# A change to a kernel

A Trainium2 kernel in raw Bass. Each change is traced through the code before it is run; then its result is given, and at the end why.

## The inputs

From the reference program:

~~~python
kernel_name = 'mk_seq_postln_d1_jaxref_r4_b46bf4'
~~~

The reference program's inputs, by name, type and shape:

~~~text
L0_attn_x: float32 [2, 2048, 256]
L0_attn_w_qkv: float32 [768, 256]
L0_attn_w_o: float32 [256, 256]
L0_attn_ln1_g: float32 [256]
L0_attn_ln1_b: float32 [256]
L0_attn_ln2_g: float32 [256]
L0_attn_ln2_b: float32 [256]
L0_attn_mlp_w1: float32 [1024, 256]
L0_attn_mlp_b1: float32 [1024]
L0_attn_mlp_w2: float32 [256, 1024]
L0_attn_mlp_b2: float32 [256]
L0_ffn_wqkv: float32 [2, 256, 1536]
L0_ffn_q_scale: float32 [2, 64]
L0_ffn_k_scale: float32 [2, 64]
L0_ffn_wo: float32 [2, 512, 256]
L0_ffn_ln_g: float32 [2, 256]
L0_ffn_ln_b: float32 [2, 256]
L0_ffn_w1: float32 [2, 256, 1364]
L0_ffn_b1: float32 [2, 1364]
L0_ffn_w2: float32 [2, 682, 256]
L0_ffn_b2: float32 [2, 256]
~~~

## The kernel

This version passes the check below. Parts that the changes do not touch are left out, as marked.

~~~python
from contextlib import ExitStack
import concourse.bass as bass
import numpy as np
from concourse import mybir
F32 = mybir.dt.float32
F32R = mybir.dt.float32r
I32 = mybir.dt.int32
ALU = mybir.AluOpType
ACT = mybir.ActivationFunctionType
AX = mybir.AxisListType
P = 128
B, SEQ, D = 2, 2048, 256
TOK = B * SEQ
NCH = TOK // P
# ... lines 15 to 19 left out
LAYERS = 2
EPS = 1e-5
# ... lines 22 to 65 left out
def a_keys(n):
    before, now = (n - 1) % 3, n % 3
    lo, hi = min(before, now), max(before, now)
    return slice(lo, hi + 1, hi - lo), (0 if now == lo else 1)
# ... lines 70 to 74 left out
def b_chunk(n):
    return 0 <= n < NCH
def b_batch_first(n):
    return n % (NCH // B) == 0
def b_out(n):
    return {NCH - 4: 1, NCH - 3: 2, NCH - 1: 4}.get(n, 5)
def b_slot(n):
    return 1 + n % 3
def b_twice(n):
    return n % 3 == 2
def b_extras(layer, n):
    return layer * (NCH - B) + (n + 1) - (n // (NCH // B) + 1)
def b_rolls(layer, n):
    return layer * ((NCH + 1 - n % 3) // 3) + n // 3 + 1
def b_columns(n):
    return slice(0 if b_batch_first(n) else -1, P)
def b_projected(n, part):
    return [(1, 2, 5), (3, 4, 6)][n][part] if n < 2 else 3 * n + (2, 1, 3)[part]
def b_steps():
    return range(B_FIRST, B_LAST)
def build(nc, io):
    x_state = nc.dram_tensor("x_state", ((LAYERS + 1) * TOK, D), F32, kind="Internal").ap()
    x_state_sh = nc.dram_tensor("x_state_sh", ((LAYERS + 1) * (TOK + P), P), F32, kind="Internal").ap()
    x_extra = nc.dram_tensor("x_extra", (LAYERS * NCH, 8, P), F32, kind="Internal").ap()
# ... lines 99 to 101 left out
    with ctx:
        def sbuf(name, shape, dt=F32, at=ctx):
            return at.enter_context(nc.sbuf_tensor(name, shape, dt))
        def sem(name):
            return ctx.enter_context(nc.semaphore(name))
        psum = ctx.enter_context(nc.psum_tensor("psum", [P, 8, 512], F32))
        bank = [psum[:, i, :] for i in range(8)]
        work = bank[0:3]
        scores = bank[3:5]
        probs_t = bank[5:7]
        heads_out = bank[7]
# ... lines 113 to 115 left out
        ident = sbuf("ident", [P, P])
# ... lines 117 to 129 left out
        g_mv = sbuf("g_mv", [P, 4, 2])
        g_ve = sbuf("g_ve", [P, 4])
# ... lines 132 to 138 left out
        h_hi, h_lo = b_h_hi[:, 0, :], b_h_lo[:, 0, :]
# ... lines 140 to 145 left out
        head_t, a_o = rope_in[:, 2:4, :].rearrange("p a d -> p (a d)"), mask[:]
        b_ctx = ExitStack()
        v_tok = [sbuf(f"v_tok{i}", [P, 512], at=b_ctx) for i in range(3)]
# ... lines 149 to 156 stand in the diff
        b_inv_t = sbuf("b_inv_t", [P, 512], at=b_ctx)
        b_o = sbuf("b_o", [P, 512], at=b_ctx)
        b_o_hi, b_o_lo = sbuf("b_o_hi", [P, 512], F32R, b_ctx), sbuf("b_o_lo", [P, 512], F32R, b_ctx)
        qk = [g_h32, g_z[:].rearrange("p (a c) d -> p a (c d)", a=2)]
        q_t_hi, q_t_lo = [sbuf(f"q_t_{h}", [P, 4, P], F32R, b_ctx) for h in ("hi", "lo")]
        k_t_lo = sbuf("k_t_lo", [P, 4, 4, P], F32R, b_ctx)
        sbuf("b_space", [P, 2576], at=b_ctx)
        squares = [sbuf("q_sq", [P, 2, 512], at=b_ctx), sbuf("k_sq", [P, 2, 512], at=b_ctx)]
# ... lines 165 to 169 left out
        b_ctx.close()
# ... lines 171 to 173 left out
        stats = sbuf("stats", [P, 6], at=a_ctx)
        mean_var = sbuf("mean_var", [P, 2], at=a_ctx)
        var_eps = sbuf("var_eps", [P, 1], at=a_ctx)
        rstd = sbuf("rstd", [P, 1], at=a_ctx)
# ... lines 178 to 210 left out
        SA = sems("a", """load0 load1 load2 load3 res0 res1 store0 store1 params phase_set
            ln_step ln_rstd z_ready xt_ready h32_ready h_hi h_lo
            projected v_copied qk_hi qk_lo stack_t kt_copied qt_copied
            scores_ready max_ready exp_ready pt_ready pt_copied select_ready pv_done head_copied
            out_steps o_ready o_hi o_lo y_ready""")
# ... lines 216 to 224 stand in the diff
        MB = sems("mb", mlp_names)
        def mlp_behind(layer):
            return (MLP_A, MA) if layer == 0 else (MLP_B, MB)
# ... lines 228 to 237 left out
        def sp_attention_a(sp):
# ... lines 239 to 244 left out
            def store(n):
                sp.wait_ge(S["y_ready"], n + 1)
                sp.dma_start(x_mid[n * P:n * P + P, :], y_out[:, n % 2, :]).then_inc(S[f"store{n % 2}"], 16)
            load(0)
            sp.dma_start(ident[:], io["ident"]).then_inc(consts_loaded, 16)
# ... lines 250 to 252 left out
            sp.dma_start(not_yet[:], io["not_yet"]).then_inc(S["params"], 16)
# ... lines 254 to 261 left out
            for s in range(A_FIRST, A_LAST):
                if a_chunk(s - 2):
                    store(s - 2)
                if a_chunk(s):
                    load_residual(s)
                if a_chunk(s + 3) and a_chunk(s + 3 + U):
                    sp.wait_ge(S["z_ready"], s + 4)
                    load(s + 3 + U)
                if s == 2 * U + 8:
                    for i in range(2):
                        sp.wait_ge(S[f"store{i}"], 16 + 16 * U)
                    sp_mlp(sp, MLP_A, MA, None, opening=True)
            for i in range(2):
                sp.wait_ge(S[f"store{i}"], 16 + 16 * (NCH // 2))
        def sp_attention(sp, layer, opening=False):
# ... lines 277 to 286 left out
            def store(n):
                sp.wait_ge(S["y_ready"], g0 + n + 1)
                sp.dma_start(x_mid[n * P:n * P + P, :], y_out[:, n % 2, :]).then_inc(S[f"store{n % 2}"], 16)
                sp.dma_start(x_mid_sh[n * P + 1:n * P + 1 + P, :], y_out[:, n % 2, P:D]).then_inc(S[f"store{n % 2}"], 16)
            def roll_values(n):
                sp.wait_ge(S["v_copied"], g0 + n + 1)
                if n >= 2:
                    sp.wait_ge(S["pv_done"], 2 * (g0 + n - 1) + 2)
                src, dst = v_tok[n % 3], v_roll[n % 2]
# ... lines 296 to 309 stand in the diff
                    sp.dma_start(t[:, :, 0, :].bitcast(F32), t[:, :, b_slot(n), :].bitcast(F32)).then_inc(S["kt_twice"], 16)
            if opening:
                load(0)
                load(1)
                sp.dma_start(rope_scale[:].rearrange("p a d -> p (a d)"), io["rope_scale"][layer * P:layer * P + P, :]).then_inc(
                    S["params"], 16)
                load(2)
                load(3)
                return
            load_mlp_weights(sp, io["w_mlp_b"][layer * P:layer * P + P, :], layer + 2)
            for s in range(-1, B_LAST):
                if b_chunk(s + 5):
                    sp.wait_ge(S["rope_ready"], g0 + s + 2)
                    load(s + 5)
                if 0 <= s < NCH - 1:
# ... lines 325 to 335 stand in the diff
                    store(s - 2)
                if b_chunk(s):
                    load_residual(s)
# ... lines 339 to 342 left out
                if s == NCH - 3:
                    for i in range(2):
                        sp.wait_ge(S[f"store{i}"], 32 + layer * 32 * (NCH // 2) + 32 * U)
            for i in range(2):
                sp.wait_ge(S[f"store{i}"], 32 + (layer + 1) * 32 * (NCH // 2))
            sp.dma_start(x_mid_sh[SEQ:SEQ + 1, :], zero_row[0:1, 1, :]).then_inc(zero_rows_stored, 16)
        def sp_mlp(sp, c, S, layer, opening=False):
# ... lines 350 to 364 left out
            def store_sum(t_local, t):
                if c is MLP_B and layer + 1 < LAYERS:
                    sp.dma_start(token_rows(x_state, (layer + 1) * TOK + t_local * GT), g_new[:]).then_inc(S["store"], 16)
                    sp.dma_start(token_rows(x_state_sh, (layer + 1) * (TOK + P) + t_local * GT + 1, slice(0, P)),
                                 g_new[:, :, P:D]).then_inc(S["store"], 16)
            def store(t_local, t):
                sp.wait_ge(S["fin_ready"], t + 1)
                if c is MLP_A:
                    sp.dma_start(token_rows(x_state, t_local * GT), g_fin[:]).then_inc(S["store"], 16)
                    sp.dma_start(token_rows(x_state_sh, t_local * GT + 1, slice(0, P)), g_fin[:, :, P:D]).then_inc(S["store"], 16)
                    return
                sp.dma_start(token_rows(io["out"], t_local * GT), g_fin[:]).then_inc(S["out_store"], 16)
            base = 0 if layer is None else layer * NGRP
            if opening == "last":
                n = 32
                store(NGRP - 1, base + NGRP - 1)
                sp.wait_ge(S["store"], base * n + (n * NGRP + n))
                if c is MLP_B:
                    sp.wait_ge(S["out_store"], base * 16 + 16 * NGRP + 16)
# ... lines 384 to 386 left out
            if opening:
# ... lines 388 to 391 left out
                if c is MLP_A:
                    sp.dma_start(row_b2[:], io["b2_a"]).then_inc(S["params"], 16)
                else:
                    sp.dma_start(vec_b[:], io["vec_b"][layer * P:layer * P + P, :]).then_inc(S["params"], 16)
                    sp.dma_start(row_b2[:], io["b2_b"][layer * P:layer * P + P, :]).then_inc(S["params"], 16)
# ... lines 397 to 408 left out
            for t in range(NGRP):
# ... lines 410 to 414 left out
                if t == 3 and next_layer(layer) < LAYERS:
                    sp.wait_ge(S["store"], base * n + 2 * n)
# ... lines 417 to 421 left out
            if next_layer(layer) < LAYERS:
                sp.wait_ge(S["store"], base * n + n * NGRP)
                return
            else:
                for half in range(2):
                    sp.wait_ge(S["fin_ready"], base + NGRP + half)
                    sp.dma_start(token_rows(io["out"], (NGRP - 1) * GT + half * 2 * P, n=2 * P),
                                 g_fin[:, 2 * half:2 * half + 2, :]).then_inc(S["out_store"], 16)
            sp.wait_ge(S["out_store"], base * 16 + 16 * NGRP + 32)
        @block.sync
        def _(sp):
            for e in range(2):
                sp.sem_inc(SA[f"store{e}"], 16)
                sp.sem_inc(SB[f"store{e}"], 32)
            sp.sem_inc(MA["store"], 32)
            sp.sem_inc(MB["store"], 32)
            sp.sem_inc(MB["out_store"], 16)
# ... lines 439 to 449 left out
        def pe_attention_a(pe):
# ... lines 451 to 456 left out
            def transpose_z(m):
                pe.wait_ge(S["z_ready"], m + 1)
                if m > 0:
                    pe.wait_ge(S["h32_ready"], m)
                if a_chunk(m - 3):
                    pe.wait_ge(S["pt_copied"], 4 * (m - 3) + 3)
                for k in range(KD):
                    mm = nc.tensor.transpose(W2[:, k * P:k * P + P], z[:, k * P:k * P + P], ident[:])
                mm.then_inc(S["xt_ready"], 1)
# ... lines 466 to 470 left out
            def project_qk(n):
                if n == 0:
                    pe.wait_ge(wa_split, SPLIT)
                pe.wait_ge(S["h_hi"], n + 1)
                pe.wait_ge(S["h_lo"], n + 1)
# ... lines 476 to 502 left out
            def scores(n, r):
# ... lines 504 to 509 left out
                pair, now = a_keys(n)
# ... lines 511 to 548 left out
            def transpose_heads(n):
                pe.wait_ge(S["head_copied"], n + 1)
                pe.wait_ge(S["pt_copied"], min(4 * n + 6, 4 * NCH))
# ... lines 552 to 556 left out
            def transpose_o(n):
                pe.wait_ge(S["o_ready"], 2 * n + 2)
                pe.wait_ge(S["qt_copied"], 2 * min(n + 3, NCH))
                if n >= NCH - 2:
                    pe.wait_ge(MA["h32_ready"], KD)
# ... lines 562 to 564 left out
            def out_project(n):
                pe.wait_ge(S["o_hi"], n + 1)
                pe.wait_ge(S["o_lo"], n + 1)
                pe.wait_ge(S["pt_copied"], min(4 * n + 9, 4 * NCH))
# ... lines 569 to 606 left out
            pe.wait_ge(S["exp_ready"], 4 * NCH)
# ... lines 608 to 614 left out
        def pe_attention(pe, layer, opening=False):
# ... lines 616 to 623 left out
            def transpose_x(n):
# ... lines 625 to 629 left out
                if n == 3:
                    pe.wait_ge(S["h_lo"], g0 + 3)
# ... lines 632 to 636 left out
                for k in range(KD):
                    mm = nc.tensor.transpose(out[:, k * P:k * P + P], src[:, k * P:k * P + P], ident[:])
                mm.then_inc(S["xt_ready"], 1)
# ... lines 640 to 645 left out
            def project_q(n):
                if n == 0:
                    pe.wait_ge(wa_split, (layer + 2) * SPLIT)
                if n < 2:
                    pe.wait_ge(S["h_hi"], g0 + n + 1)
                    pe.wait_ge(S["h_lo"], g0 + n + 1)
# ... lines 652 to 654 left out
            def project_k(n):
                if n >= 2:
                    pe.wait_ge(S["h_hi"], g0 + n + 1)
                    pe.wait_ge(S["h_lo"], g0 + n + 1)
# ... lines 659 to 662 left out
            def project_v(n):
# ... lines 664 to 667 left out
                else:
                    pe.wait_ge(S["h_lo"], g0 + min(n + 2, NCH))
# ... lines 670 to 672 left out
            def transpose_rotated(n, i):
# ... lines 674 to 676 left out
                for t in range(4):
                    mm = nc.tensor.transpose(out[:, t * P:t * P + P], rot[i][:, t * P:t * P + P], ident[:])
                mm.then_inc(S["qk_t"], 1)
            def scores(n, r):
                i = 2 * (g0 + n) + r
                if r == 0:
                    pe.wait_ge(S["kt_copied"], g0 + n + 1)
                    pe.wait_ge(S["qt_copied"], g0 + n + 1)
                    if n > 0 and b_twice(n - 1):
                        pe.wait_ge(S["kt_twice"], 32 * (layer * (NCH // 3) + n // 3))
                if n > 0:
                    pe.wait_ge(S["pt_copied"], i - 1)
                if n > 2 and r == 0:
                    pe.wait_ge(S["y_ready"], g0 + n - 2)
                at = b_slot(n) if b_batch_first(n) else slice(b_slot(n) - 1, b_slot(n) + 1)
                for j in range(2):
                    t = 2 * r + j
                    outs = []
                    for b in range(2):
                        out = bank[4 + 2 * r + b][:, j * 256:j * 256 + 256].rearrange("p (a k) -> p a k", a=2)
                        outs.append(out[:, 1, :] if b_batch_first(n) else out)
# ... lines 698 to 702 left out
                mm.then_inc(S["scores_ready"], 1)
            def transpose_probs(n, r):
                i = 2 * (g0 + n) + r
                pe.wait_ge(S["exp_ready"], i + 1)
# ... lines 707 to 712 stand in the diff
                if r == 0:
                    pe.wait_ge(S["v_copied"], g0 + max(n + 1, 2))
                    if n > 0:
                        pe.wait_ge(S["o_scaled"], g0 + n)
# ... lines 717 to 723 stand in the diff
                    for of, probs_of in blocks:
                        for b in range(2):
                            rows, h = slice(64 * b, 64 * b + 64), 2 * t + b
# ... lines 727 to 729 left out
                mm.then_inc(S["pv_done"], 1)
            def spread_inverse(n):
# ... lines 732 to 737 left out
                for t in range(4):
                    mm = nc.tensor.transpose(W2[:, t * P:t * P + P], b_inv_wide[:, t * P:t * P + P], ident[:])
                mm.then_inc(S["inv_spread"], 1)
            def out_project(n):
# ... lines 742 to 745 left out
                elif n == NCH - 1:
                    pe.wait_ge(S["pt_copied"], 2 * (g0 + NCH) - 1)
                else:
                    pe.wait_ge(S["exp_ready"], 2 * (g0 + min(n + 2, NCH - 1)) + 1)
                pe.wait_ge(S["o_hi"], g0 + n + 1)
                pe.wait_ge(S["o_lo"], g0 + n + 1)
                for k in range(c.KO):
                    mm = product3(bank[b_out(n)][:, 0:D], b_o_hi[:, k * P:k * P + P], b_o_lo[:, k * P:k * P + P],
# ... lines 754 to 767 left out
            for s in b_steps():
# ... lines 769 to 775 left out
                if s == NCH + 1:
                    pe.wait_ge(S["pt_copied"], 2 * (g0 + NCH))
# ... lines 778 to 785 left out
                    project_q(s + 2)
                if b_chunk(s + 3) and s + 3 > 2:
                    transpose_x(s + 3)
                if s == 0:
# ... lines 790 to 795 stand in the diff
                    pe.wait_ge(S["kt_copied"], g0 + NCH)
                    pe.wait_ge(S["qt_copied"], g0 + NCH)
                    pe.wait_ge(S["y_ready"], g0 + NCH - 2)
                    pe_mlp(pe, MLP_B, MB, layer, opening="z")
# ... lines 800 to 813 left out
        def hidden_bank(c, f, part=0):
            return bank[c.TURNS[(2 * f + part if c.gated else f) % 6]]
        def z_bank(c, t, k):
            return bank[(c.FIRST_Z if t % NGRP == 0 else c.Z)[k]]
        B_LOWS = [("u_lo_dve", 1), ("u_lo_pool", 1), ("u_lo_dve", 2), ("u_lo_pool", 2), ("u_lo_pool", 3), ("u_lo_dve", 3)]
        def pe_mlp(pe, c, S, layer, opening=None):
# ... lines 820 to 823 left out
            y_banks = [[bank[i] for i in c.Y[0:2]], [bank[i] for i in c.Y[2:4]]]
            def transpose_z(t, banks):
                pe.wait_ge(S["z_ready"], t + 1)
                for k in range(KD):
                    for i in range(4):
                        mm = nc.tensor.transpose(bank[banks[k]][:, i * P:i * P + P], g_z[:, i, k * P:k * P + P], ident[:])
                mm.then_inc(S["xt_ready"], 1)
# ... lines 831 to 872 left out
            def group(t, more, steady=True, first=0):
                overlap = not more and next_layer(layer) < LAYERS
                if first == 0:
                    pe.wait_ge(S["h_hi"], t + 1)
                    pe.wait_ge(S["h_lo"], t + 1)
                    pe.wait_ge(S["h_lo_pool"], t + 1)
# ... lines 879 to 894 left out
            if opening is not None:
                if opening == 0:
                    pe.wait_ge(wm_split, SPLIT if layer is None else layer * SPLIT + 2 * SPLIT)
                    pe.wait_ge(S["h_hi"], base + 1)
                    pe.wait_ge(S["h_lo"], base + 1)
                    pe.wait_ge(S["h_lo_pool"], base + 1)
# ... lines 901 to 919 left out
        def split_low(eng, engine, raw, lo, hi, hi_done, done, cols, i, before):
            eng.wait_ge(hi_done, before * SPLIT + (i + 1))
            at = piece(cols, i)
            engine.tensor_tensor(lo[:, at], raw[:, at], hi[:, at].bitcast(F32), ALU.subtract).then_inc(done, 1)
        def dve_attention_a(v):
# ... lines 925 to 931 left out
            def layer_norm_stats(m):
                v.wait_ge(S[f"load{m % U}"], 16 * (m // U + 1))
                nc.vector.bn_stats(stats[:], x_of(m)).then_inc(S["ln_step"], 1)
                v.wait_ge(S["ln_step"], 3 * m + 1)
                nc.vector.bn_aggr(mean_var[:], stats[:]).then_inc(S["ln_step"], 1)
                v.wait_ge(S["ln_step"], 3 * m + 2)
                nc.vector.tensor_scalar_add(var_eps[:], mean_var[:, 1:2], EPS).then_inc(S["ln_step"], 1)
            def normalize(m):
                v.wait_ge(S["ln_rstd"], m + 1)
                if m > 0:
                    v.wait_ge(S["xt_ready"], m)
                nc.vector.tensor_scalar(z[:], x_of(m), mean_var[:, 0:1], rstd[:], ALU.subtract,
                                        ALU.mult).then_inc(S["z_ready"], 1)
            def gain_bias(m):
                if m == 0:
                    v.wait_ge(consts_loaded, 32)
                v.wait_ge(S["xt_ready"], m + 1)
                if m > 0:
                    v.wait_ge(S["h_lo"], m)
# ... lines 951 to 966 left out
            def maxima(i):
                n, r = a_round(i)
                s = psum[:, 4 + 2 * (i % 2):6 + 2 * (i % 2), :].rearrange("p b (j a k) -> p (b j) a k", j=2, a=2)
                now = a_keys(n)[1]
# ... lines 971 to 977 left out
                nc.vector.tensor_reduce(a_neg_max[:, n % 2, r, :], s[:, :, now, :], AX.X, ALU.min).then_inc(S["max_ready"], 1)
# ... lines 979 to 1028 left out
        def dve_attention(v, layer, opening=False):
# ... lines 1030 to 1033 left out
            def h_low(n):
                v.wait_ge(S["h_hi"], g0 + n + 1)
                nc.vector.tensor_tensor(b_h_lo[:, n % 2, :], W2[:, 0:D], b_h_hi[:, n % 2, :].bitcast(F32),
                                        ALU.subtract).then_inc(S["h_lo"], 1)
# ... lines 1038 to 1074 left out
            def maxima(n, r):
                i = 2 * (g0 + n) + r
                v.wait_ge(S["scores_ready"], i + 1)
                at = psum[:, 4 + 2 * r:6 + 2 * r, :].rearrange("p b (j k) -> p (b j) k", j=2)
                if b_batch_first(n):
                    nc.vector.copy_predicated(at[:, :, P:2 * P], not_yet[:].bitcast(I32).unsqueeze(1).to_broadcast([P, 4, P]),
                                              big[:].unsqueeze(2).to_broadcast([P, 4, P])).then_inc(S["max_ready"], 1)
                else:
                    nc.vector.copy_predicated(at[:, :, P + 1:2 * P],
                                              not_yet[:, 1:P].bitcast(I32).unsqueeze(1).to_broadcast([P, 4, P - 1]),
                                              at[:, :, 0:P - 1]).then_inc(S["max_ready"], 1)
                v.wait_ge(S["max_ready"], 2 * i + 1)
                nc.vector.tensor_reduce(neg_max[:, r, :], at[:, :, P + b_columns(n).start:2 * P], AX.X, ALU.min).then_inc(
                    S["max_ready"], 1)
            def invert_sums(n):
                v.wait_ge(S["exp_ready"], 2 * (g0 + n) + 2)
# ... lines 1091 to 1093 left out
            def scale_o(n):
                v.wait_ge(S["r_copied"], g0 + n + 1)
                v.wait_ge(S["pv_done"], 2 * (g0 + n) + 2)
# ... lines 1097 to 1104 left out
            def add_residual(n):
                v.wait_ge(S["wo_ready"], g0 + n + 1)
                v.wait_ge(S[f"res{n % 2}"], 16 * ((g0 + n) // 2 + 1))
                v.wait_ge(S[f"store{n % 2}"], 32 + 32 * ((g0 + n) // 2))
                nc.vector.tensor_tensor(y_out[:, n % 2, :], bank[b_out(n)][:, 0:D], x_res[:, n % 2, :], ALU.add).then_inc(S["y_ready"], 1)
            if opening == 1:
                v.wait_ge(S["h_hi"], g0 + 2)
                nc.vector.tensor_tensor(b_h_lo[:].rearrange("p n d -> p (n d)"), bank[mlp_behind(layer)[0].Z[0]][:],
                                        b_h_hi[:].rearrange("p n d -> p (n d)").bitcast(F32), ALU.subtract).then_inc(S["h_lo"], 2)
# ... lines 1114 to 1174 left out
        def rotate(engine, i, n, done):
            x = qk[i][:, n % 2, :].rearrange("p (h d) -> p h d", d=64)
            half = 32
            def table(a, lo, hi):
                return rope[:, a, lo:hi].unsqueeze(1).to_broadcast([P, 8, hi - lo])
# ... lines 1180 to 1187 left out
        def dve_mlp(v, c, S, layer, opening=None):
# ... lines 1189 to 1191 left out
                return g_in[slot][:, i, 0:2, :].rearrange("p a d -> p (a d)")
            def norm_stats(t, slot):
                v.wait_ge(S[f"load{slot}"], m_load_count(c, t, slot))
# ... lines 1195 to 1206 stand in the diff
                    ins = nc.vector.tensor_scalar(g_z[:, i, :], ln_in(slot, i), g_mv[:, i, 0:1],
                                                  g_rstd[:, i:i + 1], ALU.subtract, ALU.mult)
                ins.then_inc(S["z_ready"], 1)
            def gain_bias(t):
                v.wait_ge(S["xt_ready"], t + 1)
                for k in range(KD):
                    nc.vector.tensor_scalar(g_h32[:, k, :], z_bank(c, t, k)[:], vec[:, g0c + k:g0c + k + 1],
                                            vec[:, g0c + 2 + k:g0c + 3 + k], ALU.mult, ALU.add).then_inc(S["h32_ready"], 1)
            def h_low(t):
                v.wait_ge(S["h_hi"], t + 1)
                nc.vector.tensor_tensor(g_h_lo[:, 1, :], g_h32[:, 1, :], g_h_hi[:, 1, :].bitcast(F32),
                                        ALU.subtract).then_inc(S["h_lo"], 1)
# ... lines 1219 to 1238 left out
            def add_product(t, slot, half):
                if half == 0:
                    v.wait_ge(S["res_ready"], t + 1)
                    if c is MLP_B and next_layer(layer) < LAYERS:
                        v.wait_ge(S["store"], t * 32 + 32)
                v.wait_ge(S["y_ready"], t * 2 + (half + 1))
                for i in range(2 * half, 2 * half + 2):
                    y = bank[c.Y[i]]
# ... lines 1247 to 1253 left out
            def finish_stats(t, slot, at=slice(0, 4), more=0):
# ... lines 1255 to 1263 left out
                nc.vector.tensor_scalar_add(f_ve[:, at], f_mv[:, at, 1], EPS).then_inc(S["f_var"], 1)
            def finish(t, slot, at=slice(0, 4), more=0):
                if at.start == 0:
                    if c is MLP_A:
                        v.wait_ge(S["store"], t * 32 + 32)
                    else:
                        v.wait_ge(S["out_store"], t * 16 + 16)
# ... lines 1271 to 1323 left out
            if opening == 2:
                v.wait_ge(S["params"], 16 if layer is None else layer * 32 + 32)
# ... lines 1326 to 1350 left out
        def split_high(a, raw, hi, loaded, hi_done, cols, i, before):
            a.wait_ge(loaded, before * 16 + 16)
            at = piece(cols, i)
            nc.scalar.activation(hi[:, at], raw[:, at], ACT.Copy).then_inc(hi_done, 1)
        def act_attention_a(a):
            c, S = ATT_A, SA
            W0, W1, W2, O = bank[0], bank[1], bank[2], bank[3]
            def h_high(m):
                a.wait_ge(S["h32_ready"], m + 1)
                if m > 0:
                    a.wait_ge(S["projected"], 2 * m)
                nc.scalar.activation(h_hi, h32[:], ACT.Copy).then_inc(S["h_hi"], 1)
# ... lines 1363 to 1372 left out
            def copy_v(n):
                a.wait_ge(S["projected"], 2 * n + 2)
                if n >= VRING:
                    a.wait_ge(S["pv_done"], 4 * (n - VRING + 1) + 4)
                nc.scalar.activation(v_aug[:, n % VRING, :, 0:16], W1[:, 0:256].rearrange("p (h d) -> p h d", d=16),
                                     ACT.Copy).then_inc(S["v_copied"], 1)
            def copy_k_t(n, half):
                a.wait_ge(S["stack_t"], 4 * n + 2 * half + 1)
                if n >= 3:
                    a.wait_ge(S["scores_ready"], 4 * (n - 2) + 2 * half + 2)
                nc.scalar.activation(k_t[:, 4 * half:4 * half + 4, n % 3, :], W0[:].rearrange("p (t q) -> p t q", q=P),
                                     ACT.Copy).then_inc(S["kt_copied"], 1)
            def exponentials(i):
                n, r = a_round(i)
                a.wait_ge(S["max_ready"], 2 * i + 2)
                if i >= 2:
                    a.wait_ge(S["pt_ready"], i - 1)
                now = a_keys(n)[1]
                for k in range(4):
                    b, j = k // 2, k % 2
                    at = j * 256 + now * P
                    ins = nc.scalar.activation(a_probs[:, i % 2, k, :], bank[4 + 2 * (i % 2) + b][:, at:at + P], ACT.Exp,
                                               bias=a_neg_max[:, n % 2, r, k:k + 1], scale=-1.0)
                ins.then_inc(S["exp_ready"], 1)
            def copy_probs(i):
                r = i % 4
                a.wait_ge(S["pt_ready"], i + 1)
                if i >= 4:
                    a.wait_ge(S["pv_done"], i - 3)
                nc.scalar.activation(p_now[:, r, :, :].rearrange("p h q -> p (h q)"), W2[:], ACT.Copy).then_inc(S["pt_copied"], 1)
            def copy_heads(n):
                a.wait_ge(S["pv_done"], 4 * n + 4)
                if n > 0:
                    a.wait_ge(S["out_steps"], 3 * n - 2)
                nc.scalar.activation(head_t, O[:], ACT.Copy).then_inc(S["head_copied"], 1)
            def o_high(n):
# ... lines 1409 to 1411 left out
                nc.scalar.activation(a_o_hi, W1[:, 0:D], ACT.Copy).then_inc(S["o_hi"], 1)
# ... lines 1413 to 1440 left out
        def act_attention(a, layer, opening=False):
            c, S, g0 = ATT_B, SB, layer * NCH
            W0, W1, W2 = bank[0], bank[2], bank[1]
            early = [bank[i] for i in mlp_behind(layer)[0].Z]
            def h_high(n):
                a.wait_ge(S["xt_ready"], g0 + n + 1)
                a.wait_ge(S["projected"], 3 * g0 + b_projected(n - 2, 2))
                nc.scalar.activation(b_h_hi[:, n % 2, :], W2[:, 0:D], ACT.Copy).then_inc(S["h_hi"], 1)
            def copy_qk(n, i):
# ... lines 1450 to 1454 left out
                nc.scalar.activation(qk[i][:, n % 2, :], src[:], ACT.Copy)
                nc.scalar.activation(squares[i][:, n % 2, :], src[:], ACT.Square).then_inc(S[squared], 1)
            def copy_v(n):
                a.wait_ge(S["projected"], 3 * g0 + b_projected(n, 2))
                if n >= 3:
                    a.wait_ge(S["pv_done"], 2 * (g0 + n - 3) + 2)
                    a.wait_ge(S[f"roll{n % 3}"], 32 * b_rolls(layer, n - 3))
                nc.scalar.activation(v_tok[n % 3][:], (early[0], bank[3], W2)[min(n, 2)][:], ACT.Copy).then_inc(S["v_copied"], 1)
            def k_t_high(n):
                a.wait_ge(S["qk_t"], 2 * (g0 + n) + 1)
                if n >= 3:
                    a.wait_ge(S["scores_ready"], 2 * (g0 + n - 2) + 2)
                nc.scalar.activation(k_t_hi[:, :, b_slot(n), :], W1[:].rearrange("p (t q) -> p t q", q=P), ACT.Copy).then_inc(
                    S["kt_hi"], 1)
            def q_t_high(n):
                a.wait_ge(S["qk_t"], 2 * (g0 + n) + 2)
                if n >= 1:
                    a.wait_ge(S["scores_ready"], 2 * (g0 + n - 1) + 2)
                nc.scalar.activation(q_t_hi[:], W0[:].rearrange("p (t q) -> p t q", q=P), ACT.Copy).then_inc(S["qt_hi"], 1)
            def exponentials(n, r):
                i = 2 * (g0 + n) + r
# ... lines 1476 to 1483 stand in the diff
                        src = bank[4 + 2 * r + b][:, j * 256 + P + c0:j * 256 + 2 * P]
                        h = 4 * r + 2 * j + b
                        ins = nc.scalar.activation(b_probs[:, r, 2 * b + j, 1 + c0:1 + P], src, ACT.Exp,
                                                   bias=neg_max[:, r, 2 * b + j:2 * b + j + 1], scale=-1.0,
                                                   accum_out=row_sum[:, n % 2, h:h + 1])
                ins.then_inc(S["exp_ready"], 1)
            def copy_probs(n, r):
                i = 2 * (g0 + n) + r
                a.wait_ge(S["pt_ready"], i + 1)
                if n > 0:
# ... lines 1494 to 1499 stand in the diff
                    a.wait_ge(zero_rows_stored, layer * 32 + 16)
                if g0 + n > 0:
                    a.wait_ge(S["inv_spread"], g0 + n)
                nc.scalar.activation(b_inv_wide[:].rearrange("p (h d) -> p h d", d=64),
                                     b_inv[:].unsqueeze(2).to_broadcast([P, 8, 64]), ACT.Copy).then_inc(S["inv_wide"], 1)
            def copy_spread(n):
# ... lines 1506 to 1508 left out
                nc.scalar.activation(b_inv_t[:], W2[:], ACT.Copy).then_inc(S["r_copied"], 1)
            def o_high(n):
# ... lines 1511 to 1513 left out
                nc.scalar.activation(b_o_hi[:], b_o[:], ACT.Copy).then_inc(S["o_hi"], 1)
            if opening == 1:
                a.wait_ge(S["xt_ready"], g0 + 2)
                nc.scalar.activation(b_h_hi[:].rearrange("p n d -> p (n d)"), early[0][:], ACT.Copy).then_inc(S["h_hi"], 2)
# ... lines 1518 to 1529 left out
            for s in b_steps():
# ... lines 1531 to 1539 left out
                if b_chunk(s):
                    copy_probs(s, 0)
                if b_chunk(s + 2) and s + 2 > 1:
                    copy_qk(s + 2, 1)
# ... lines 1544 to 1549 stand in the diff
                    h_high(s + 3)
                if b_chunk(s + 1):
                    k_t_high(s + 1)
                    q_t_high(s + 1)
# ... lines 1554 to 1563 left out
        def act_mlp(a, c, S, layer, opening=False):
            vec, b0 = (vec_a, 8) if c is MLP_A else (vec_b, 10)
            def h_high(t):
                a.wait_ge(S["h32_ready"], t * KD + KD)
                nc.scalar.activation(g_h_hi[:], g_h32[:], ACT.Copy).then_inc(S["h_hi"], 1)
# ... lines 1569 to 1581 left out
            def high(t, f):
# ... lines 1583 to 1585 left out
                nc.scalar.activation(u_hi[0:r, f, :], src[f % RING][0:r, :], ACT.Copy).then_inc(S["u_hi"], 1)
# ... lines 1587 to 1614 left out
        def pool_attention_a(pool):
            S = SA
            def inverse_std(m):
                pool.wait_ge(S["ln_step"], 3 * m + 3)
                if m > 0:
                    pool.wait_ge(S["z_ready"], m)
                nc.gpsimd.tensor_tensor(rstd[:], var_eps[:], minus_half[:, 0:1], ALU.pow).then_inc(S["ln_rstd"], 1)
            def h_low(m):
                pool.wait_ge(S["h_hi"], m + 1)
                nc.gpsimd.tensor_tensor(h_lo, h32[:], h_hi.bitcast(F32), ALU.subtract).then_inc(S["h_lo"], 1)
            def select(i):
                r = i % 4
                pool.wait_ge(S["pt_copied"], i + 1)
                now, before = p_now[:, r, :, :], p_before[:, r, :, :]
                if not a_batch_first(i // 4):
                    nc.gpsimd.affine_select(before, now, [[0, 4], [-1, P]], ALU.is_ge, 0.0, base=-1, channel_multiplier=1)
                nc.gpsimd.affine_select(now, now, [[0, 4], [1, P]], ALU.is_ge, 0.0, base=0, channel_multiplier=-1).then_inc(
                    S["select_ready"], 1)
# ... lines 1633 to 1650 left out
        def pool_attention(pool, layer, opening=False):
            S, g0 = SB, layer * NCH
            def tables(n):
                pool.wait_ge(S[f"load{n % U}"], b_load_count(layer, n))
                if n == 0:
                    pool.wait_ge(S["params"], 16 + 16 * layer)
# ... lines 1657 to 1672 left out
                pool.wait_ge(S["norm2_ready"], g0 + n + 1)
                nc.gpsimd.tensor_tensor(rnorm[:], norm2c[:], minus_half[:], ALU.pow).then_inc(S["rnorm_ready"], 1)
            def select(n, r):
# ... lines 1676 to 1682 stand in the diff
                for n in range(2):
                    tables(n)
                    if n == 1:
# ... lines 1686 to 1704 left out
                    select(s, 1)
                if b_chunk(s + 2) and s + 2 > 1:
                    inverse_norms(s + 2)
# ... lines 1708 to 1714 stand in the diff
                nc.gpsimd.tensor_tensor(g_h_lo[:, 0, :], g_h32[:, 0, :], g_h_hi[:, 0, :].bitcast(F32),
                                        ALU.subtract).then_inc(S["h_lo_pool"], 1)
            def residual(t, slot, steady):
# ... lines 1718 to 1721 left out
                for i in range(2):
                    half = slice(i * P, i * P + P)
                    ins = nc.gpsimd.tensor_tensor(g_sum[slot][:, :, half], src[:, :, i, :],
                                                  row_b2[:, half].unsqueeze(1).to_broadcast([P, 4, P]), ALU.add)
# ... lines 1726 to 1733 left out
            def group(t, slot, more, before, steady, pieces):
# ... lines 1735 to 1747 left out
                elif more:
                    pool.wait_ge(S["z_ready"], t + 2)
# ... lines 1750 to 1752 left out
                if before and not overlap:
# ... lines 1754 to 1765 left out
            pool.wait_ge(S["params"], 16 if layer is None else layer * 32 + 32)
# ... lines 1767 to 1816 left out
    base = ((half + np.float32(0.4 * dim)) / np.float32(1.4 * dim)).astype(np.float32)
# ... lines 1818 to 1865 left out
~~~

## The check

Each version is built for the chip and then run in the instruction-level simulator with its race detector on. The run must end, and the outputs must be finite and agree with the reference within bounds. A version can fail by a data race, a semaphore race, a deadlock, NaN or inf, wrong values, a read of memory that it has not written, or a refusal by the build. The simulator fills memory that was never written with NaN and refuses most reads of bytes that still belong to an earlier tile.

## Change 1, to the kernel above

~~~diff
--- before.py
+++ after.py
@@ -149,8 +149,9 @@
         v_roll = [sbuf(f"v_roll{i}", [P, 512], at=b_ctx) for i in range(2)]
         b_probs = sbuf("b_probs", [P, 2, 4, 1 + P], at=b_ctx)
         bp_now, bp_before = [sbuf(n, [P, 2, 4, P], at=b_ctx) for n in ("bp_now", "bp_before")]
+        extra_t = sbuf("extra_t", [8, P], at=b_ctx)
         k_t_hi = sbuf("k_t_hi", [P, 4, 4, P], F32R, b_ctx)
-        sbuf("p_space", [P, 504], at=b_ctx)
+        sbuf("p_space", [P, 376], at=b_ctx)
         neg_max = sbuf("neg_max", [P, 2, 4], at=b_ctx)
         row_sum = sbuf("row_sum", [P, 2, 8], at=b_ctx)
         b_inv, b_inv_wide = sbuf("b_inv", [P, 8], at=b_ctx), sbuf("b_inv_wide", [P, 512], at=b_ctx)
@@ -216,9 +217,9 @@
         SB = sems("b", """load0 load1 load2 load3 res0 res1 store0 store1 params
             xt_ready h_hi h_lo projected v_copied q_squared k_squared norm2_part norm2_ready rnorm_ready
             rope_ready q_parts k_parts q_rot k_rot qk_t kt_hi qt_hi kt_copied qt_copied
-            scores_ready max_ready exp_ready pt_ready pt_copied select_ready extra_saved extra0 extra1 roll0 roll1 roll2 kt_twice pv_done
+            scores_ready max_ready exp_ready pt_ready pt_copied select_ready extra_ready extra_copied extra_saved extra before_ready roll0 roll1 roll2 kt_twice pv_done
             inv_ready inv_wide inv_spread r_copied o_scaled o_hi o_lo wo_ready y_ready""")
-        mlp_names = """load0 load1 old0 old1 store out_store params stats var rstd z_ready xt_ready h32_ready h_hi h_lo h_lo_pool
+        mlp_names = """load0 load1 old0 old1 store out_store params stats rstd z_ready xt_ready h32_ready h_hi h_lo h_lo_pool
             in_ready gate_ready hid_ready u_hi u_lo_dve u_lo_pool y_ready y_added res_ready
             f_sum f_stats f_var f_rstd fin_ready"""
         MA = sems("ma", " ".join(n for n in mlp_names.split() if n not in ("hid_ready", "u_lo_pool", "out_store")))
@@ -296,14 +297,13 @@
                 sp.dma_start(dst[1:P, :], src[0:P - 1, :]).then_inc(S[f"roll{n % 3}"], 16)
                 sp.dma_start(dst[0:1, :], src[P - 1:P, :]).then_inc(S[f"roll{n % 3}"], 16)
             def save_extra(n):
-                sp.wait_ge(S["exp_ready"], 2 * (g0 + n) + 2)
-                sp.dma_start(x_extra[g0 + n].rearrange("k q -> q k"), b_probs[:, :, :, 0].rearrange("p r k -> p (r k)"),
-                             allow_slow_non_contiguous=True).then_inc(S["extra_saved"], 16)
-            def place_extra(n, r):
-                sp.wait_ge(S["select_ready"], 2 * (g0 + n) + r + 1)
+                sp.wait_ge(S["extra_copied"], b_extras(layer, n))
+                sp.dma_start(x_extra[g0 + n], extra_t[:]).then_inc(S["extra_saved"], 16)
+            def place_extra(n):
+                sp.wait_ge(S["before_ready"], 2 * b_extras(layer, n))
                 sp.wait_ge(S["extra_saved"], 16 * b_extras(layer, n))
-                sp.dma_start(bp_before[0:1, r, :, :].rearrange("o k q -> o (k q)"),
-                             x_extra[g0 + n, 4 * r:4 * r + 4, :].rearrange("k q -> (k q)").unsqueeze(0)).then_inc(S[f"extra{r}"], 16)
+                sp.dma_start(bp_before[0:1, :, :, :].rearrange("o r k q -> o (r k q)"),
+                             x_extra[g0 + n].rearrange("k q -> (k q)").unsqueeze(0)).then_inc(S["extra"], 16)
             def repeat_keys(n):
                 sp.wait_ge(S["kt_copied"], g0 + n + 1)
                 for t in (k_t_hi, k_t_lo):
@@ -325,11 +325,9 @@
                     roll_values(s)
                 if b_chunk(s) and not b_batch_first(s):
                     save_extra(s)
-                    place_extra(s, 0)
+                    place_extra(s)
                 if s == NCH - 2:
                     sp_mlp(sp, MLP_B, MB, layer, opening=True)
-                if b_chunk(s) and not b_batch_first(s):
-                    place_extra(s, 1)
                 if b_chunk(s + 1) and b_twice(s + 1):
                     repeat_keys(s + 1)
                 if b_chunk(s - 2):
@@ -707,6 +705,10 @@
                 for k in range(4):
                     mm = nc.tensor.transpose(bank[4 + 2 * r][:, k * P:k * P + P], b_probs[:, r, k, 1:1 + P], ident[:])
                 mm.then_inc(S["pt_ready"], 1)
+            def transpose_extra(n):
+                pe.wait_ge(S["exp_ready"], 2 * (g0 + n) + 2)
+                nc.tensor.transpose(bank[7][0:8, 0:P], b_probs[:, :, :, 0].rearrange("p r k -> p (r k)"), ident[:]).then_inc(
+                    S["extra_ready"], 1)
             def values(n, r):
                 i = 2 * (g0 + n) + r
                 pe.wait_ge(S["select_ready"], i + 1)
@@ -717,7 +719,7 @@
                 blocks = [(v_tok[n % 3], bp_now)]
                 if not b_batch_first(n):
                     blocks.insert(0, (v_roll[(n - 1) % 2], bp_before))
-                    pe.wait_ge(S[f"extra{r}"], 16 * b_extras(layer, n))
+                    pe.wait_ge(S["extra"], 16 * b_extras(layer, n))
                     pe.wait_ge(S[f"roll{(n - 1) % 3}"], 32 * b_rolls(layer, n - 1))
                 for j in range(2):
                     t = 2 * r + j
@@ -790,6 +792,8 @@
                     transpose_probs(s, 0)
                 if s == NCH - 2:
                     out_project(s - 2)
+                if b_chunk(s) and not b_batch_first(s):
+                    transpose_extra(s)
                 if b_chunk(s):
                     transpose_probs(s, 1)
                 if s == NCH - 1:
@@ -1195,12 +1199,12 @@
                 for i in range(4):
                     ins = nc.vector.bn_stats(g_stats[:, i, :], ln_in(slot, i))
                 ins.then_inc(S["stats"], 1)
-                v.wait_ge(S["stats"], 2 * t + 1)
+                v.wait_ge(S["stats"], 3 * t + 1)
                 for i in range(4):
                     ins = nc.vector.bn_aggr(g_mv[:, i, :], g_stats[:, i, :])
                 ins.then_inc(S["stats"], 1)
-                v.wait_ge(S["stats"], 2 * t + 2)
-                nc.vector.tensor_scalar_add(g_ve[:], g_mv[:, :, 1], EPS).then_inc(S["var"], 1)
+                v.wait_ge(S["stats"], 3 * t + 2)
+                nc.vector.tensor_scalar_add(g_ve[:], g_mv[:, :, 1], EPS).then_inc(S["stats"], 1)
             def normalize(t, slot):
                 v.wait_ge(S["rstd"], t + 1)
                 for i in range(4):
@@ -1476,8 +1480,6 @@
                 a.wait_ge(S["max_ready"], 2 * i + 2)
                 if n > 0:
                     a.wait_ge(S["pt_ready"], i - 1)
-                    if not b_batch_first(n - 1):
-                        a.wait_ge(S["extra_saved"], 16 * b_extras(layer, n - 1))
                 c0 = b_columns(n).start
                 for b in range(2):
                     for j in range(2):
@@ -1494,6 +1496,11 @@
                     a.wait_ge(S["pv_done"], i - 1)
                 nc.scalar.activation(bp_now[:, r, :, :].rearrange("p k q -> p (k q)"), bank[4 + 2 * r][:], ACT.Copy).then_inc(
                     S["pt_copied"], 1)
+            def copy_extra(n):
+                a.wait_ge(S["extra_ready"], b_extras(layer, n))
+                if b_extras(layer, n) > 1:
+                    a.wait_ge(S["extra_saved"], 16 * b_extras(layer, n) - 16)
+                nc.scalar.activation(extra_t[:], bank[7][0:8, 0:P], ACT.Copy).then_inc(S["extra_copied"], 1)
             def widen_inverse(n):
                 a.wait_ge(S["inv_ready"], g0 + n + 1)
                 if n == 0:
@@ -1544,6 +1551,8 @@
                     copy_qk(s + 2, 0)
                 if b_chunk(s - 1):
                     o_high(s - 1)
+                if b_chunk(s) and not b_batch_first(s):
+                    copy_extra(s)
                 if b_chunk(s):
                     copy_probs(s, 1)
                 if b_chunk(s + 3) and s + 3 > 3:
@@ -1676,7 +1685,8 @@
                 pool.wait_ge(S["pt_copied"], 2 * (g0 + n) + r + 1)
                 now, before = bp_now[:, r, :, :], bp_before[:, r, :, :]
                 if not b_batch_first(n):
-                    nc.gpsimd.affine_select(before, now, [[0, 4], [-1, P]], ALU.is_ge, 0.0, base=-1, channel_multiplier=1)
+                    nc.gpsimd.affine_select(before, now, [[0, 4], [-1, P]], ALU.is_ge, 0.0, base=-1, channel_multiplier=1).then_inc(
+                        S["before_ready"], 1)
                 nc.gpsimd.affine_select(now, now, [[0, 4], [1, P]], ALU.is_ge, 0.0, base=0, channel_multiplier=-1).then_inc(
                     S["select_ready"], 1)
             if opening:
@@ -1708,7 +1718,7 @@
             pool.wait_ge(S["y_ready"], g0 + NCH)
         def pool_mlp(pool, c, S, layer, opening=None):
             def inverse_std(t):
-                pool.wait_ge(S["var"], t + 1)
+                pool.wait_ge(S["stats"], 3 * t + 3)
                 nc.gpsimd.tensor_tensor(g_rstd[:], g_ve[:], minus_half[:, 0:4], ALU.pow).then_inc(S["rstd"], 1)
             def h_low(t):
                 pool.wait_ge(S["h_hi"], t + 1)
~~~

### Trace

1. The hunks in order.
- SBUF: adds `extra_t` [8, P] before `k_t_hi`; `p_space` goes from 504 to 376.
- Semaphores: SB loses `extra0`, `extra1` and gains `extra_ready`, `extra_copied`, `extra`, `before_ready`. `var` leaves `mlp_names`.
- SP: `save_extra` stores `extra_t`, and `place_extra(n)` fills row 0 of `bp_before` for both rounds. The second call, after `sp_mlp`, goes.
- PE: new `transpose_extra` into `bank[7][0:8, 0:P]`; `values` waits on `extra`; the call sits between `transpose_probs(s, 0)` and `(s, 1)`.
- DVE: `norm_stats` counts three `stats` per group.
- ACT: `exponentials` loses its `extra_saved` wait; new `copy_extra` before `copy_probs(s, 1)`.
- Pool: `before` select increments `before_ready`; `inverse_std` waits `stats` 3t+3.

2. SBUF sizes. `extra_t` costs 128 fp32 per partition, and 128 + 376 = 504. So `neg_max` and everything after it stay where they were; only `k_t_hi` moves, by 512 bytes into former padding. Which buffers of other phases overlay this range is in left-out lines. Total size is unchanged.

3. Semaphore number. SB: minus 2, plus 4. MA and MB: minus 1 each through `var`. The net is zero, so the budget of 256 that the Trainium skill's overview gives is not touched.

4. `b_extras` by hand, NCH 32, B 2. n = 1: 2 − 1 = 1. n = 15: 15. n = 17: 18 − 2 = 16. n = 31: 30. Layer 1, n = 1: 30 + 1 = 31. Chunks 0 and 16 are skipped by `not b_batch_first`. `extra_ready` and `extra_copied` rise by one per such chunk, `before_ready` by two, `extra_saved` and `extra` by 16. The waits `b_extras`, `2 * b_extras` and `16 * b_extras` agree, across both layers.

5. Operands of the transpose. `b_probs[:, :, :, 0]` has strides 516 for r and 129 for k; 516 = 4·129, so `(r k)` merges to 8 columns of stride 129. The input is [128, 8] fp32 against the [128, 128] `ident`, and the output is [8, 128] fp32, 512 bytes inside one bank at partition 0. ACT reads PSUM partitions 0–7 and writes SBUF partitions 0–7. Both are legal. Row r·4+k of `extra_t` goes to `x_extra[g0 + n]`, then to `bp_before[0:1]` in `(r k q)` order: the same layout as before.

6. Are all transposed bytes written? For a chunk that is not the batch's first, `b_columns(n).start` is −1, so `exponentials` writes from column `1 + c0` = 0, for both rounds. `transpose_extra` waits `exp_ready` 2(g0+n)+2, so all eight columns of n = 1 are written first.

7. Bank 7: who else uses it? `maxima` and `exponentials` of round 1 use banks 6 and 7; `scores(n, 1)` writes them. The `exp_ready` wait places the transpose after ACT's last read, and DVE's `maxima` precedes that through `max_ready`. The next writer, `scores(n+1, 1)`, waits `pt_copied` at i − 1 = 2(g0+n)+2, which is `copy_probs(n, 1)`. ACT issues `copy_extra(n)` before it and the skill's PSUM page calls the ScalarE queue strict FIFO, with increments firing on completion. Could `transpose_probs(n, 1)` or `out_project` hit bank 7? They take bank 6 and banks 1, 2, 4, 5. No collision there.

8. The last chunk. After `transpose_extra(31)`, PE reaches `pe_mlp(..., opening="z")` with waits on `kt_copied`, `qt_copied` and `y_ready`, none covering `copy_extra(31)`. Would `FIRST_Z` include bank 7? Its value is left out. The waits guard W1 = bank 2, W0 = bank 0 and `out_project(29)` = bank 2, which points at banks 0 and 2. Later, `values(31, 0)` waits on `extra`, which needs `copy_extra(31)`, and s = NCH + 1 waits for every `pt_copied`.

9. The removed wait in `exponentials`. It protected column 0 of `b_probs` from being overwritten while the DMA read it. Now PE reads that column. `exponentials(n+1, 0)` waits `pt_ready` 2(g0+n)+1, which is only `transpose_probs(n, 0)`, and `transpose_extra(n)` follows that on PE. Can ACT overwrite column 0 of round 0 too early? `max_ready` for n+1 needs `scores(n+1, 0)`, which waits `pt_copied` 2(g0+n)+1, so ACT must have run `copy_probs(n, 0)`. From there the printed ACT order is `copy_qk` twice, `o_high(s - 1)`, `copy_extra(s)`, `copy_probs(s, 1)`. No `exponentials` stands between, so the next one is after `a.wait_ge(S["extra_ready"], b_extras(layer, n))`. That wait closes the hazard.

10. `extra_t` reuse. `copy_extra` waits `extra_saved` at 16·(k − 1) before overwriting; k = 1 skips it, and layer 1's k = 31 waits 480, all thirty of layer 0. `save_extra` waits `extra_copied`. `place_extra` waits the full `extra_saved`, so the DRAM read follows the write and one save is in flight at a time.

11. `bp_before`. Row 0 is written by the DMA after `before_ready` 2·`b_extras`, thus after both `before` selects. The next DMA needs both selects of the next chunk. Those wait `pt_copied`, and `copy_probs(n+1, 1)` waits `pv_done` 2(g0+n+1), the end of `values(n, 1)`. So `extra` never has two DMAs mixed under one wait, and PE has finished reading.

12. Does `values(s, 0)` now deadlock? It needs `extra`, hence `select(s, 1)`, `copy_probs(s, 1)` and `transpose_probs(s, 1)`. PE issues `transpose_probs(s, 1)` right after `transpose_extra(s)`; `values(s, 0)` cannot stand between. On ACT, the work before `copy_probs(s, 1)` is `copy_qk(s + 2)`, whose k and q projections come before `transpose_probs(s, 1)` (`project_q(s + 2)` is printed earlier, and k precedes q by `(2, 1, 3)`). Then `o_high(s - 1)`, which depends on scaled output of s−1; `values(s, 0)` already waits `o_scaled` g0+n. Then `copy_extra(s)`, whose previous store SP issued earlier. No cycle shows. Pool's work between its two selects is left out.

13. SP at s = 30: `place_extra(30)` now waits for `select(30, 1)` before `sp_mlp(opening=True)`. None of the printed producers of that select needs the MLP loads, and the printed PE opening comes at s = 31. No cycle here.

14. `stats`: t = 0 gives waits 1, 2 and Pool 3; t = 1 gives 4, 5, 6. The third increment is `g_ve`, so Pool reads it complete. `inverse_std` is the printed user of `var` and was changed; any other user is unseen.

15. Forecast. The riskiest new access is PE's read of column 0 of `b_probs` against `exponentials(n+1, 0)`, closed by ACT's order through the `extra_ready` wait. Remaining risk lies in `FIRST_Z` and the SBUF overlay of the shifted `k_t_hi`. The printed lines show no fault, so a pass is expected.

Verdict before the run: it passes the check (chance of passing: 83 in 100).

### Result

The version failed with a data race.

~~~text
RaceCondition: Single-core race (core 0)
WRITE(v_roll1) without proper synchronization with prior op WRITE(v_roll1) that updates b_roll0 to 192, but this WRITE only waited on b_roll0 >= 160. Both are SDMA packets (numbered per (queue, engine) ring, over the whole run, in the order their producers registered them): prior is packets on HWDGE queue of SP (qSPDynamicHW) engines 0,1,2,3,4,5,6,7,8,9,10,11,12,13,14,15 (#315 on engine 0); current is packets on HWDGE queue of SP (qSPDynamicHW) engines 0,1,2,3,4,5,6,7,8,9,10,11,12,13,14,15 (#335 on engine 0): same ring (engine 0), but no packet from #315 up to (not including) #335 carries DMB  [cut]
Prior Instruction I-575 :  SP DMACopy out=[dt.float32@v_roll1_set:[[512, 1], [32, 16], [1, 32]]] in=[dt.float32@v_tok0_set+65024:[[512, 1], [32, 16], [1, 32]]] queue=qSPDynamicHW mode=Copy oob_is_err=True cce_op=AluOpType.bypass single_packet=False ant_dge_precooked=False  update:S[b_roll0]+=16
Current Instruction I-607 :  SP DMACopy out=[dt.float32@v_roll1_set:[[512, 1], [32, 16], [1, 32]]] in=[dt.float32@v_tok2_set+65024:[[512, 1], [32, 16], [1, 32]]] queue=qSPDynamicHW mode=Copy oob_is_err=True cce_op=AluOpType.bypass single_packet=False ant_dge_precooked=False  update:S[b_roll2]+=16
~~~

## Trying a fix

The prior write brings `b_roll0` to 192 = 32 * 6: the row-0 copy of `roll_values(15)`. The current one, from `v_tok2`, is `roll_values(17)`; both fill `v_roll[1]`. It waits for `v_copied` 18 and `pv_done` 34, the end of `values(16, 1)`. Chunk 16 opens a batch, so its `values` skips the roll wait, and no printed wait before the copy counts 192; 160 is chunk 12's roll. The ring does not order write after write, and the message, cut at DMB, finds no barrier. Likely the old 128-row `save_extra`, with its waits, gave the order by accident; the 8-row store from `extra_t` lost it. A repair can count roll n - 2 before `v_roll[n % 2]` is rewritten. In `roll_values` that covers every chunk; a wait in `values(16, r)` would hold PE for unused data.

~~~diff
--- before.py
+++ after.py
@@ -294,4 +294,5 @@
                 if n >= 2:
                     sp.wait_ge(S["pv_done"], 2 * (g0 + n - 1) + 2)
+                    sp.wait_ge(S[f"roll{(n - 2) % 3}"], 32 * b_rolls(layer, n - 2))
                 src, dst = v_tok[n % 3], v_roll[n % 2]
                 sp.dma_start(dst[1:P, :], src[0:P - 1, :]).then_inc(S[f"roll{n % 3}"], 16)
~~~

For n = 17 the new wait is `roll0` at 192, both copies of chunk 15. In layer 1 the count is 32 * (11 + 6) = 544, which fits eleven rolls per layer on that semaphore. SP issued those copies two chunks earlier, so no deadlock follows, and the next increment of the same semaphore comes after the wait. Chunks 0 and 1 of layer 1 follow rolls that `values(30, r)` and `values(31, r)` counted. The risk left is another order that the old store gave unseen. Chance of passing: 85 in 100.

The patched version passed the check.

The run confirms that counting roll n - 2 in `roll_values` removes the report and exposes no second fault; it does not show what covered the pair before. No chip ran it. The patch cures the fault: SP now waits for chunk 15's roll to land before it rewrites `v_roll[1]`, though that roll is still never read. "In `roll_values` that covers every chunk" is too wide: the wait stands under `if n >= 2:`.

## Why change 1 failed

The deciding rule is the message's, supported by the Trainium skill's DMA page: one queue does not order two DMAs' writes, so on SP's queue only a counted completion does.

The gap also stands in the passing kernel. Its likely cover was incidental: the old `save_extra`, queued on SP after the roll and spread over 128 partitions, with ACT (`exponentials`) and SP waiting for `extra_saved`. SP's wait stays in `place_extra`. The store now has eight rows, at most 8 engines by that page, the lowest-numbered ones; what the checker credited before is open.

That page's strongly ordered semaphore write might still cover the roll through `extra`, if `place_extra` uses all 16 engines. Chip harm is therefore unclear.

The trace in hindsight. No step visited `roll_values`. Step 9's answer for "column 0 of `b_probs`" holds, but it did not ask which earlier DMAs on SP's queue the old save and the waits on it had covered. Step 5 called the new store "the same layout as before"; the bytes agree, but the DMA went from 128 partitions to 8, so its engine count fell, and this was not counted.

Step 15's "The printed lines show no fault" is false. `if not b_batch_first(n):` guards the roll wait in `values`, whereas the caller of `roll_values` takes chunk 15 as well. Following `v_roll[1]` through chunks 15, 16 and 17 shows the second write with no wait on the first, which the wait in the patched version supplies.

Steps 4, 7 and 10, on the `b_extras` counts, bank 7 and the reuse of `extra_t`, hold.

To carry over. When a change deletes a wait on a DMA or reshapes that DMA, list the earlier DMAs on the same queue and check that some chain of waits still puts their completion before the next write of each buffer they write, especially at batch edges where the consumer is skipped.
